# A change to a kernel

A Trainium2 kernel in raw Bass. Each change is traced through the code before it is run; then its result is given, and at the end why.

## The inputs

From the reference program:

~~~python
kernel_name = 'mk_lm_tower_d1_tok_ids1024_r4_3bb9a3'
~~~

The reference program's inputs, by name, type and shape:

~~~text
x: int32 [8, 256]
L0_tok_emb: float32 [7500, 256]
L0_tok_attn_w: float32 [4, 4, 256, 256]
L0_tok_attn_b: float32 [4, 4, 256]
L0_tok_ln_a: float32 [4, 2, 256]
L0_tok_ln_b: float32 [4, 2, 256]
L0_tok_w1: float32 [4, 256, 1024]
L0_tok_b1: float32 [4, 1024]
L0_tok_w2: float32 [4, 1024, 256]
L0_tok_b2: float32 [4, 256]
L0_tok_norm_a: float32 [256]
L0_tok_norm_b: float32 [256]
L0_attn_gamma: float32 [256]
L0_attn_w_qkv: float32 [256, 3072]
L0_attn_w_out: float32 [1024, 256]
L0_attn_pm_k: float32 [16, 16, 64]
L0_attn_pm_v: float32 [16, 16, 64]
L0_ffn_gate_w: float32 [256, 16]
L0_ffn_gate_b: float32 [16]
L0_ffn_ew1: float32 [16, 256, 512]
L0_ffn_ew3: float32 [16, 256, 512]
L0_ffn_ew2: float32 [16, 512, 256]
L0_ffn_sw1: float32 [2, 256, 512]
L0_ffn_sw3: float32 [2, 256, 512]
L0_ffn_sw2: float32 [2, 512, 256]
~~~

## The kernel

This version passes the check below. Parts that the changes do not touch are left out, as marked.

~~~python
import concourse.bass as bass
from concourse import mybir
from contextlib import ExitStack
import numpy as np
F32 = mybir.dt.float32
I32 = mybir.dt.int32
U32 = mybir.dt.uint32
ALU = mybir.AluOpType
ACT = mybir.ActivationFunctionType
AX = mybir.AxisListType
P = 128
B, S, D = 8, 256, 256
# ... lines 13 to 15 left out
L, H, DK, F, V = 4, 16, 16, 1024, 7500
# ... lines 17 to 19 left out
HEADS2, DH2, PM = 16, 64, 16
INNER = HEADS2 * DH2
CT = INNER // P
KEYS2 = PM + P
# ... lines 24 to 28 left out
NEG = float(np.finfo(np.float32).min)
# ... lines 30 to 45 left out
def embed_and_encoder(nc, io, h, wqkv, wout, s_w2):
    ctx = ExitStack()
    with ctx:
        sb = lambda name, shape, dt=F32: ctx.enter_context(nc.sbuf_tensor(name, shape, dt))
        pb = lambda name, shape: ctx.enter_context(nc.psum_tensor(name, shape, F32))
# ... lines 51 to 53 left out
        rows = [sb(f"rows{i}", [P, 3, D]) for i in range(2)]
# ... lines 55 to 57 left out
        ident = sb("ident", [P, P])
        qmask = sb("qmask", [P, STRIP])
        half = sb("half", [P, NT])
# ... lines 61 to 79 left out
        probs = [sb(f"probs{i}", [P, 2, S]) for i in range(8)]
        pts = [sb(f"pts{i}", [P, 2, NT, P]) for i in range(8)]
# ... lines 82 to 86 left out
        bank = [pb(f"bank{i}", [P, 512]) for i in range(8)]
        order, ring = [], [0]
        def use(u, b=None):
            if b is None:
                b = ring[0] % 4
                ring[0] += 1
            order.append((u, b))
# ... lines 94 to 103 left out
        for g in range(1, 9):
# ... lines 105 to 108 left out
            for j in range(4):
                u = 4 * (g - 1) + j
                use((u // 16, "pt", u % 16), 4 + u % 2)
# ... lines 112 to 143 left out
        def acquire(pe, t, u):
            b, use = place[u]
            pe.wait_ge(s_free[b], t * USES[b] + use + 1)
            return bank[b]
        def filled(ins, u):
            ins.then_inc(s_full[place[u][0]], 1)
        def take(eng, t, u):
            b, use = place[u]
            eng.wait_ge(s_full[b], t * USES[b] + use + 1)
            return bank[b]
        def release(ins, u):
            ins.then_inc(s_free[place[u][0]], 1)
        def evacuated(eng, t, u):
            b, use = place[u]
            eng.wait_ge(s_free[b], t * USES[b] + use + 2)
# ... lines 159 to 165 left out
        def _(sp):
            sp.dma_start(idx[:], io["idx"]).then_inc(s_idx, 16)
            sp.dma_start(pe_sb[:], io["pe"]).then_inc(s_const, 16)
            sp.dma_start(ident[:], io["ident"]).then_inc(s_const, 16)
            sp.dma_start(qmask[:], io["qmask"]).then_inc(s_const, 16)
            for l in range(L):
# ... lines 172 to 175 left out
                sp.dma_start(rows[l % 2][:], io["rows"][l].partition_broadcast(P)).then_inc(s_w[l % 2], 16)
# ... lines 177 to 183 left out
        def _(pool):
            nc.gpsimd.memset(half[:], 0.5).then_inc(sems["sd1_ready"], 1)
# ... lines 186 to 193 left out
            def root(T, k, a, t):
                T[f"var{k}_ready"].wait(pool, a + 1, t)
                nc.gpsimd.tensor_tensor(sd[a][:], mv[a][:, :, 1], half[:], ALU.pow).then_inc(sems[f"sd{k}_ready"], 1)
# ... lines 197 to 207 left out
        def _(pe):
            pe.wait_ge(s_const, 48)
            def transposed(t, u, src, T, ready, n):
                g = acquire(pe, t, u)
                T[ready].wait(pe, n, t)
                for k in range(KD):
                    for i in range(NT):
                        last = pe.transpose(g[:, k * S + i * P:k * S + i * P + P],
                                            src[:, i, k * P:(k + 1) * P], ident[:])
# ... lines 217 to 219 left out
            for l2, lp, p, t in turns(pe):
# ... lines 221 to 224 left out
                def feature_major(a, name, w):
                    g = acquire(pe, t, (a, name, 0))
# ... lines 227 to 231 left out
                def token_major(a, name, src, w, kt):
                    g = acquire(pe, t, (a, name, 0))
# ... lines 234 to 238 left out
                def scores(grp):
                    a = grp // 4
                    if grp % 4 == 0:
                        evacuated(pe, t, (a, "q", 0))
                        evacuated(pe, t, (a, "k", 0))
# ... lines 244 to 246 left out
                    for odd in range(2):
                        for j in range(4):
                            if not odd:
                                gs.append(acquire(pe, t, units[j]))
                            r = slice(32 * j, 32 * j + 32)
# ... lines 252 to 256 left out
                def turn_probs(u):
                    a, i = divmod(u, 16)
                    g = acquire(pe, t, (a, "pt", i))
                    evacuated(pe, t, (a, "S", i))
                    for x in range(2):
                        for kb in range(NT):
                            last = pe.transpose(g[:, (NT * x + kb) * P:(NT * x + kb + 1) * P], probs[u % 8][:, x, kb * P:(kb + 1) * P], ident[:])
                    filled(last, (a, "pt", i))
                def pv(grp):
                    a = grp // 4
                    if grp % 4 == 0:
                        acquire(pe, t, (a, "o", 0))
                    for j in (2, 3):
                        evacuated(pe, t, (a, "pt", 4 * (grp % 4) + j))
                    qt, c = (grp % 4) // 2, grp % 2
                    for x in range(2):
                        for kb in range(NT):
                            for j in range(4):
                                out = bank[6 + a][32 * j:32 * j + 32, c * S + qt * P:c * S + (qt + 1) * P]
                                last = pe.matmul(out, v[a][:, kb, 4 * c + j, x, :], pts[(4 * grp + j) % 8][:, x, kb, :],
# ... lines 277 to 279 left out
                def ffn_up(a, i):
                    evacuated(pe, t, (a, "y2T", 0))
                    g = acquire(pe, t, (a, "w1", i))
# ... lines 283 to 288 left out
                def ffn_down(a):
                    g = acquire(pe, t, (a, "w2", 0))
                    for i in range(NT):
                        for f in range(FT):
                            if i == 0 and f % 2 == 0:
                                evacuated(pe, t, (a, "w1", f // 2))
# ... lines 295 to 297 left out
                def qkv(a):
                    evacuated(pe, t, (a, "yT", 0))
# ... lines 300 to 304 left out
                def project_out(a):
                    evacuated(pe, t, (a, "o", 0))
# ... lines 307 to 311 left out
                for grp in range(1, 9):
# ... lines 313 to 316 left out
                    for j in range(4):
                        turn_probs(4 * (grp - 1) + j)
# ... lines 319 to 338 left out
        def _(act):
            for l2, lp, p, t in turns(act):
# ... lines 341 to 343 left out
                def y_out(a, name, ln):
                    u = (a, name, 0)
                    g = take(act, t, u)
# ... lines 347 to 350 left out
                    release(last, u)
                def exps(u):
                    a, i = divmod(u, 16)
                    un = (a, "S", i)
                    T["max_ready"].wait(act, u + 1)
                    g = bank[place[un][0]]
                    qt, c, j = i // 8, (i // 4) % 2, i % 4
                    for x in range(2):
                        col = qt * H + 8 * c + 2 * j + x
                        last = nc.scalar.activation(probs[u % 8][:, x, :], g[:, x * S:(x + 1) * S], ACT.Exp,
                                                    bias=nmax[a][:, col:col + 1], accum_out=rsum[a][:, col:col + 1])
                    release(last, un)
                def copy_pt(u):
                    un = (u // 16, "pt", u % 16)
                    g = take(act, t, un)
                    release(nc.scalar.activation(pts[u % 8][:], g[:].rearrange("p (x k s) -> p x k s", x=2, k=NT), ACT.Copy), un)
                def r_out(a):
                    u = (a, "rT", 0)
                    g = take(act, t, u)
                    release(nc.scalar.activation(rT[a][:], g[:], ACT.Copy), u)
                def relu(a, i):
                    u = (a, "w1", i)
                    g = take(act, t, u)
# ... lines 374 to 377 left out
                    release(last, u)
                def k_out(a):
                    u = (a, "k", 0)
                    g = take(act, t, u)
# ... lines 382 to 384 left out
                    release(last, u)
# ... lines 386 to 392 left out
                for grp in range(1, 9):
                    for j in range(4):
# ... lines 395 to 398 left out
                        if j % 2:
                            copy_pt(4 * (grp - 1) + j)
# ... lines 401 to 408 left out
        def _(dve):
# ... lines 410 to 460 left out
            for l2, lp, p, t in turns(dve):
# ... lines 462 to 467 left out
                def q_out(a):
                    u = (a, "q", 0)
                    g = take(dve, t, u)
# ... lines 471 to 475 left out
                    release(last, u)
                def v_out(a):
                    u = (a, "v", 0)
                    g = take(dve, t, u)
                    gv = g[:].rearrange("p (i n x d) -> p i n x d", i=NT, x=2, d=DK)
                    bv = rows[lp][:, R_BV, :].rearrange("p (n x d) -> p n x d", x=2, d=DK)
# ... lines 482 to 485 left out
                    release(last, u)
                def row_max(u):
                    a, i = divmod(u, 16)
                    g = take(dve, t, (a, "S", i))
                    qt, c, j = i // 8, (i // 4) % 2, i % 4
                    col = qt * H + 8 * c + 2 * j
                    nc.vector.tensor_reduce(nmax[a][:, col:col + 2], g[:].rearrange("p (x s) -> p x s", x=2),
                                            AX.X, ALU.max, negate=True).then_inc(sems["max_ready"], 1)
                def copy_pt(u):
                    un = (u // 16, "pt", u % 16)
                    g = take(dve, t, un)
                    release(nc.vector.tensor_copy(pts[u % 8][:], g[:].rearrange("p (x k s) -> p x k s", x=2, k=NT)), un)
                def recips(a):
                    evacuated(dve, t, (a, "S", 15))
# ... lines 500 to 503 left out
                def o_norm(a):
                    evacuated(dve, t, (a, "rT", 0))
                    g = take(dve, t, (a, "o", 0))
                    release(nc.vector.tensor_tensor(oT[a][:].rearrange("p k s -> p (k s)"), g[:],
                                                    rT[a][:].rearrange("p k s -> p (k s)"), ALU.mult), (a, "o", 0))
                def residual(a, name, row):
                    u = (a, name, 0)
                    g = take(dve, t, u)
                    ins = nc.vector.tensor_tensor(h[:, 2 * p + a], h[:, 2 * p + a], g[:].rearrange("p (i d) -> p i d", i=NT), ALU.add)
                    release(ins, u)
                    evacuated(dve, t, u)
                    return nc.vector.tensor_tensor(h[:, 2 * p + a], h[:, 2 * p + a],
                                                   rows[lp][:, row:row + 1, :].to_broadcast((P, NT, D)), ALU.add)
                def relu(a, i):
                    u = (a, "w1", i)
                    g = take(dve, t, u)
# ... lines 520 to 523 left out
                    release(last, u)
# ... lines 525 to 533 left out
                for grp in range(1, 9):
                    for j in range(4):
                        if grp < 8:
                            row_max(4 * grp + j)
                        if j % 2:
                            copy_pt(4 * (grp - 1) + j - 1)
# ... lines 540 to 563 left out
                residual_add(1, "w2", R_B2)
                chain.whole()
def windowed_attention(nc, io, h, wqkv, wout, s_w2):
    ctx = ExitStack()
    with ctx:
        sb = lambda name, shape, dt=F32: ctx.enter_context(nc.sbuf_tensor(name, shape, dt))
        pb = lambda name, shape: ctx.enter_context(nc.psum_tensor(name, shape, F32))
        sem = lambda name: ctx.enter_context(nc.semaphore(name))
        ident = sb("w_ident", [P, P])
        mask = sb("mask", [P, 1, KEYS2])
# ... lines 574 to 580 stand in the diff
        mv2 = [sb(f"w_mv2{a}", [P, NT, 2]) for a in range(2)]
        sd = [sb(f"w_sd{a}", [P, NT]) for a in range(2)]
        sd2 = [sb(f"w_sd2{a}", [P, NT]) for a in range(2)]
        den = [sb(f"w_den{a}", [P, NT]) for a in range(2)]
        rstd = [sb(f"w_rstd{a}", [P, NT]) for a in range(2)]
        yn = [sb(f"w_yn{a}", [P, NT, D]) for a in range(2)]
        yT = [sb(f"w_yT{a}", [P, KD, S]) for a in range(2)]
        qT = [sb(f"w_qT{a}", [P, CT, S]) for a in range(2)]
        kT = [sb(f"w_kT{a}", [P, CT, NT, KEYS2]) for a in range(2)]
        v = [sb(f"w_v{a}", [P, NT, INNER]) for a in range(2)]
# ... lines 591 to 598 stand in the diff
        scratch = sb("w_scratch", [P, 17])
        bank = [pb(f"w_bank{i}", [P, 512]) for i in range(8)]
        NEXT = 1
        second = [(1, n, i, 0) for n in "qkv" for i in range(4)]
        first = [(0, n, i, NEXT) for n in "qkv" for i in range(4)]
        between = {(0, 3): second[:3]}
        for g in range(1, 4):
            for x, j in enumerate((0, 2, 3)):
                between[g, j] = [second[3 * g + x]]
        between[4, 0] = [(0, "yT", 0, NEXT)]
# ... lines 609 to 612 left out
        between[8, 1] = [first[9]]
        tail = first[10:]
        order, ring = [], [0]
        def use(u, b=None):
            if b is None:
                b = ring[0] % 4
                ring[0] += 1
            order.append((u, b))
        for g in range(9):
            if g < 8:
# ... lines 623 to 633 stand in the diff
                    use(tuple(u), 4 + n if g == 0 else None)
        use((1, "o", 3), 7)
        use((1, "rT", 3))
        for *u, _ in tail:
            use(tuple(u))
        use((1, "wo", 0))
        ahead_units = [tuple(u[:3]) for key in sorted(between) for u in between[key] if u[3]]
        ahead_units += [tuple(u[:3]) for u in tail]
        place = {u: (b, sum(c == b for _, c in order[:n])) for n, (u, b) in enumerate(order)}
        USES = [sum(c == b for _, c in order) for b in range(8)]
        made = lambda part, u: part == "turn" or (u in ahead_units) == (part == "before")
        made_on = {(part, b): [place[u][1] for u, c in order if c == b and made(part, u)] + [USES[b]]
                   for part in ("before", "turn", "last") for b in range(8)}
        assert not any(made_on["last", b][0] for b in range(8))
        part = ["before"]
        def base(u, t):
            return (t if u in ahead_units else t + 1) * USES[place[u][0]]
        def signals(u):
            b, use = place[u]
            uses = made_on[part[0], b]
# ... lines 654 to 667 left out
        def acquire(pe, t, u):
            b, use = place[u]
            pe.wait_ge(s_free[b], base(u, t) + use + 1)
            return bank[b]
        def filled(ins, u):
            ins.then_inc(s_full[place[u][0]], signals(u))
        def take(eng, t, u):
            b, use = place[u]
            eng.wait_ge(s_full[b], base(u, t) + use + 1)
            return bank[b]
        def release(ins, u):
            ins.then_inc(s_free[place[u][0]], signals(u))
        def evacuated(eng, t, u):
            b, use = place[u]
            eng.wait_ge(s_free[b], base(u, t) + use + 2)
        def turns(eng):
            with eng.Fori(0, PAIRS - 1) as t:
                part[0] = "turn"
                yield t, False
            part[0] = "last"
            yield PAIRS - 1, True
            part[0] = "before"
        block = ctx.enter_context(nc.Block())
        @block.sync
        def _(sp):
            for dst, src in ((ident[:], io["ident"]), (mask[:], io["mask"]), (normab[:], io["normab"].partition_broadcast(P)),
                             (gamma[:], io["gamma"]), (pmk[:], io["pmk"]), (pmv[:], io["pmv"])):
                sp.dma_start(dst, src).then_inc(s_const, 16)
        @block.gpsimd
        def _(pool):
# ... lines 698 to 700 left out
            with pool.Fori(0, PAIRS) as t:
                T = tallies(t)
                for k in range(4):
                    a, second = divmod(k, 2)
                    T["var_ready"].wait(pool, k + 1)
                    if not second:
                        ins = nc.gpsimd.tensor_tensor(sd[a][:], mv[a][:, :, 1], expo[:, 0, :], ALU.pow)
                    else:
                        ins = nc.gpsimd.tensor_tensor(sd2[a][:], den[a][:], expo[:, 1, :], ALU.pow)
                    ins.then_inc(sems["sd_ready"], 1)
        @block.tensor
        def _(pe):
            pe.wait_ge(s_const, 16 * NCONST)
            pe.wait_ge(s_w2, 32)
            def project(u, t):
# ... lines 716 to 718 left out
                if n == "yT":
                    g = acquire(pe, t, u)
                    tallies(t)["yn_ready"].wait(pe, 1 + a)
                    for k in range(KD):
                        for i in range(NT):
                            last = pe.transpose(g[:, k * S + i * P:k * S + i * P + P],
                                                yn[a][:, i, k * P:(k + 1) * P], ident[:])
                    return filled(last, u)
                if n == "q" and i == 0:
                    evacuated(pe, t, (a, "yT", 0))
                g = acquire(pe, t, u)
# ... lines 730 to 735 left out
                else:
                    w, half = divmod(i, 2)
                    for k in range(KD):
                        last = pe.matmul(g[:], yT[a][:, k, w * P:(w + 1) * P],
                                         wqkv[:, k, 2 * INNER + half * 512:2 * INNER + (half + 1) * 512],
                                         start=(k == 0), stop=(k == KD - 1))
                filled(last, u)
            def project_out(a, t):
                u = (a, "wo", 0)
                g = acquire(pe, t, u)
                evacuated(pe, t, (a, "o", 2))
                evacuated(pe, t, (a, "o", 3))
# ... lines 748 to 754 left out
            for t, final in turns(pe):
                T = tallies(t)
                def scores(grp):
                    a, w = grp // 4, (grp % 4) // 2
                    units = [(a, "S", 4 * (grp % 4) + j) for j in range(4)]
                    gs = []
                    for x in range(2):
                        for j in range(4):
                            if not x:
                                gs.append(acquire(pe, t, units[j]))
                            c = 2 * (2 * (grp % 2) + j // 2) + x
                            r = slice(64 * (j % 2), 64 * (j % 2) + 64)
                            last = pe.matmul(gs[j][:, x * KEYS2:(x + 1) * KEYS2], qT[a][r, c, w * P:(w + 1) * P],
# ... lines 768 to 794 stand in the diff
                    g = acquire(pe, t, u)
                    T["rb_ready"].wait(pe, grp + 1)
                    for m in range(4):
                        last = pe.transpose(g[:, m * P:(m + 1) * P], rb[grp % 2][:, 2 * m:2 * m + 2, :], ident[:])
                    filled(last, u)
                def fill(units):
                    for *u, ahead in units:
                        if not (ahead and final):
                            project(tuple(u), t + ahead)
                for grp in range(9):
# ... lines 805 to 812 stand in the diff
                            r_T(grp - 2)
                        fill(between.get((grp, j), ()))
                pv(7)
                r_T(7)
                fill(tail)
                project_out(1, t)
        @block.scalar
        def _(act):
            act.wait_ge(s_const, 16 * NCONST)
            def evacuate(u, t):
                a, n, i = u
                if n == "yT":
                    g = take(act, t, u)
                    for k in range(KD):
                        last = nc.scalar.activation(yT[a][:, k, :], g[:, k * S:(k + 1) * S], ACT.Copy, scale=gamma[:, k:k + 1])
                    release(last, u)
                if n == "q":
                    g = take(act, t, u)
                    release(nc.scalar.activation(qT[a][:, 2 * i:2 * i + 2, :], g[:].rearrange("p (x s) -> p x s", x=2),
                                                 ACT.Copy, scale=float(DH2 ** -0.5)), u)
                if n == "v" and i % 2 == 0:
                    g = take(act, t, u)
                    release(nc.scalar.activation(v[a][:, i // 2, 0:512], g[:], ACT.Copy), u)
            for u in ahead_units:
                evacuate(u, 0)
            for t, final in turns(act):
                T = tallies(t)
                def fill(units):
                    for *u, ahead in units:
                        if not (ahead and final):
                            evacuate(tuple(u), t + ahead)
                def exps(u):
                    a, i = divmod(u, 16)
                    un = (a, "S", i)
                    T["max_ready"].wait(act, u + 1)
                    g = bank[place[un][0]]
# ... lines 849 to 862 stand in the diff
                    release(nc.scalar.activation(rT[grp % 2][:], g[:].rearrange("p (m s) -> p m s", m=4), ACT.Copy), u)
                for grp in range(9):
# ... lines 865 to 875 stand in the diff
                r_out(7)
                fill(tail)
        @block.vector
        def _(dve):
            for i in range(8):
                nc.vector.memset(scratch[:, i:i + 1], 0.0).then_inc(s_free[i], made_on["before", i][0] + 1)
                if made_on["before", i][0]:
                    nc.vector.memset(scratch[:, 9 + i:10 + i], 0.0).then_inc(s_full[i], made_on["before", i][0])
            dve.wait_ge(s_const, 16 * NCONST)
            for a in range(2):
                last = nc.vector.tensor_copy(kT[a][:, :, 0, 0:PM], pmk[:, :, 0, :])
                last = nc.vector.tensor_copy(kT[a][:, :, 1, 0:PM], pmk[:, :, 0, :])
# ... lines 888 to 943 left out
            def evacuate(u, t):
                a, n, i = u
                if n == "k":
                    g = take(dve, t, u)
                    release(nc.vector.tensor_copy(kT[a][:, 2 * i:2 * i + 2, :, PM:],
                                                  g[:].rearrange("p (x w s) -> p x w s", x=2, w=2)), u)
                if n == "v" and i % 2:
                    g = take(dve, t, u)
                    release(nc.vector.tensor_copy(v[a][:, i // 2, 512:], g[:]), u)
                if n == "wo":
                    g = take(dve, t, u)
                    release(nc.vector.tensor_tensor(h[:, 2 * t + a], h[:, 2 * t + a], g[:].rearrange("p (i d) -> p i d", i=NT), ALU.add), u)
# ... lines 956 to 962 left out
            for t, final in turns(dve):
# ... lines 964 to 973 left out
                            evacuate(tuple(u), t + ahead)
                def mask_scores(u):
                    a, i = divmod(u, 16)
                    g = take(dve, t, (a, "S", i))
                    gv = g[:, 0:2 * KEYS2].rearrange("p (x s) -> p x s", x=2)
                    link(nc.vector.tensor_tensor(gv, gv, mask[:].to_broadcast((P, 2, KEYS2)), ALU.add))
                def row_max(u):
                    a, i = divmod(u, 16)
                    after()
                    g = bank[place[(a, "S", i)][0]]
# ... lines 984 to 994 stand in the diff
                    link(nc.vector.reciprocal(rinv[a][:, 8 * i:8 * i + 8], rsum[a][:, 8 * i:8 * i + 8]))
                    after()
                    nc.vector.tensor_copy(rb[grp % 2][:], rinv[a][:, 8 * i:8 * i + 8].rearrange("p (n x) -> p n x", x=1)
                                          .to_broadcast((P, 8, DH2))).then_inc(sems["rb_ready"], 1)
                def o_norm(grp):
                    a, w, half = grp // 4, (grp % 4) // 2, grp % 2
                    evacuated(dve, t, (a, "rT", grp % 4))
                    g = take(dve, t, (a, "o", grp % 4))
                    release(nc.vector.tensor_tensor(oT[a][:, 4 * half:4 * half + 4, w * P:(w + 1) * P],
                                                    g[:].rearrange("p (m s) -> p m s", m=4), rT[grp % 2][:],
                                                    ALU.mult), (a, "o", grp % 4))
                for grp in range(9):
                    if grp < 8:
                        for j in range(4):
# ... lines 1009 to 1020 stand in the diff
                    if grp >= 2:
                        o_norm(grp - 2)
                o_norm(7)
                fill(tail)
                evacuate((1, "wo", 0), t)
                if not final:
                    chain.whole()
class Ring:
    def __init__(self, banks, full, free, order):
        assert len(order) % len(banks) == 0
        self.banks, self.full, self.free = banks, full, free
        self.uses = len(order) // len(banks)
        self.place = {u: (i % len(banks), i // len(banks)) for i, u in enumerate(order)}
    def acquire(self, pe, t, u):
        b, use = self.place[u]
        pe.wait_ge(self.free[b], t * self.uses + use + 1)
        return self.banks[b]
    def filled(self, ins, u):
        ins.then_inc(self.full[self.place[u][0]], 1)
    def take(self, eng, t, u):
        b, use = self.place[u]
        eng.wait_ge(self.full[b], t * self.uses + use + 1)
        return self.banks[b]
    def release(self, ins, u):
        ins.then_inc(self.free[self.place[u][0]], 1)
    def evacuated(self, eng, t, u):
        b, use = self.place[u]
        eng.wait_ge(self.free[b], t * self.uses + use + 2)
# ... lines 1049 to 1055 left out
class ExpertLoads:
    def __init__(self, io, XS, sb, sem):
        self.io, self.XS = io, XS
        self.we = [sb(f"we{a}", [P, 6 * HID]) for a in range(2)]
        self.rows = [sb(f"xrows{a}", [P, -(-CAP // P), D]) for a in range(2)]
# ... lines 1061 to 1068 left out
    def places(self, sp, e, a):
        full = CAP // P
        src = self.XS.rearrange("(e r) d -> e r d", e=E)[e]
        sp.dma_start(self.rows[a][:, 0:full, :], src[:, 0:full * P, :].rearrange("e (i p) d -> p (e i) d", p=P)).then_inc(self.s_rows[a], 16)
        sp.dma_start(self.rows[a][0:CAP - full * P, full, :], src[:, full * P:, :].rearrange("e r d -> (e r) d")).then_inc(self.s_rows[a], 16)
def mixture(nc, io, h):
# ... lines 1075 to 1077 left out
    with ExitStack() as ctx:
        sb = lambda name, shape, dt=F32: ctx.enter_context(nc.sbuf_tensor(name, shape, dt))
        x_all = sb("x_all", [P, T16, D])
        ident = sb("m_ident", [P, P])
        zeros = sb("zeros", [P, 4, D])
# ... lines 1083 to 1085 left out
        loads = ExpertLoads(io, XS, sb, lambda name: ctx.enter_context(nc.semaphore(name)))
        with ExitStack() as c2:
# ... lines 1088 to 1093 left out
            gate(nc, io, h, x_all, xT, ident, zeros, XS, YS, s_zero, shared, s_shared, keys, pick, wsel)
            shared_and_slots(nc, io, h, x_all, xT, ident, XS, s_zero, shared, s_shared, keys, pick, slot_u, loads)
        experts(nc, io, h, ident, YS, wsel, slot_u, loads)
def gate(nc, io, h, x_all, xT, ident, zeros, XS, YS, s_zero, shared, s_shared, keys, pick, wsel):
    ctx = ExitStack()
    T16 = B * NT
    with ctx:
        sb = lambda name, shape, dt=F32: ctx.enter_context(nc.sbuf_tensor(name, shape, dt))
# ... lines 1102 to 1130 left out
        def _(sp):
            sp.dma_start(ident[:], io["ident"]).then_inc(s_const, 16)
# ... lines 1133 to 1137 left out
            for r in range(0, E * CAP, 4 * P):
                sp.dma_start(XS[r:r + 4 * P, :].rearrange("(p r) d -> p r d", r=4), zeros[:]).then_inc(s_zero, 16)
            sp.dma_start(YS[E * CAP:, :], zeros[0:1, 0, :]).then_inc(s_zero, 16)
        @block.gpsimd
        def _(pool):
            nc.gpsimd.memset(zeros[:], 0.0).then_inc(s_zero, 1)
# ... lines 1144 to 1150 left out
        def _(pe):
            pe.wait_ge(s_const, 64)
            with pe.Fori(0, PAIRS) as t:
                for a in range(2):
                    g = ring.acquire(pe, t, (a, "xT"))
                    pe.wait_ge(s_xn, 2 * t + a + 1)
                    for k in range(KD):
                        for i in range(NT):
                            last = pe.transpose(g[:, k * S + i * P:k * S + i * P + P], xn[a][:, i, k * P:(k + 1) * P], ident[:])
                    ring.filled(last, (a, "xT"))
                for a in range(2):
                    g = ring.acquire(pe, t, (a, "lg"))
                    ring.evacuated(pe, t, (a, "xT"))
# ... lines 1164 to 1169 left out
        def _(act):
            with act.Fori(0, PAIRS) as t:
                for a in range(2):
                    g = ring.take(act, t, (a, "xT"))
                    gv = g[:].rearrange("p (k s) -> p k s", k=KD)
                    nc.scalar.activation(xs[a][:], gv, ACT.Copy)
                    ring.release(nc.scalar.activation(xT[:, :, bass.ds((2 * t + a) * S, S)], gv, ACT.Copy), (a, "xT"))
                for a in range(2):
                    g = ring.take(act, t, (a, "lg"))
                    ring.release(nc.scalar.activation(logit[:, bass.ds((2 * t + a) * NT, NT), :],
                                                      g[:, 0:NT * E].rearrange("p (i e) -> p i e", i=NT), ACT.Copy), (a, "lg"))
            act.wait_ge(s_lsub, 1)
            nc.scalar.activation(lexp[:], work[:], ACT.Exp).then_inc(s_lexp, 1)
        @block.vector
        def _(dve):
# ... lines 1185 to 1187 left out
            with dve.Fori(0, PAIRS) as t:
# ... lines 1189 to 1209 left out
                for a in range(2):
# ... lines 1211 to 1214 left out
                    ring.acquire(dve, t, (a, "xT"))
# ... lines 1216 to 1248 left out
def shared_and_slots(nc, io, h, x_all, xT, ident, XS, s_zero, shared, s_shared, keys, pick, slot_u, loads):
# ... lines 1250 to 1252 left out
    with ctx:
        sb = lambda name, shape, dt=F32: ctx.enter_context(nc.sbuf_tensor(name, shape, dt))
        sem = lambda name: ctx.enter_context(nc.semaphore(name))
        same = sb("same", [P, P])
        before = sb("before", [P, P])
# ... lines 1258 to 1299 left out
        def _(sp):
            for dst, src in ((same, "same"), (before, "before"), (bits, "bits"), (base, "base")):
                sp.dma_start(dst[:], io[src]).then_inc(s_const, 16)
            for a in range(2):
                loads.up(sp, slice(a, a + 1), a)
                loads.down(sp, slice(a, a + 1), a)
            sp.wait_ge(loads.s_scat, 16 * TOPK * T16)
            for a in range(2):
                loads.places(sp, slice(a, a + 1), a)
# ... lines 1309 to 1317 left out
        def _(pe):
            kv = keys[:].rearrange("p (x t) e -> p x (t e)", x=2)
            for x in range(2):
                last = pe.transpose(sps[:, x * P:(x + 1) * P], kv[:, x, :], ident[:])
# ... lines 1322 to 1324 left out
            def turn(t, between):
                for a in range(2):
                    for i in range(UP):
                        u = (a, "up", i)
                        e, m = divmod(i, HT)
                        g = ring.acquire(pe, t, u)
# ... lines 1331 to 1337 left out
                for a in range(2):
                    u = (a, "down", 0)
                    g = ring.acquire(pe, t, u)
                    ring.evacuated(pe, t, (a, "up", UP - 1))
                    for i in range(NT):
                        for k in range(UP):
                            e, m = divmod(k, HT)
# ... lines 1345 to 1355 left out
            def sums(n):
# ... lines 1357 to 1363 left out
                if n == 13:
                    pe.wait_ge(s_tail, 4)
                    for x in range(2):
                        last = pe.transpose(sps[:, x * P:(x + 1) * P], slots[:, x, :], ident[:])
# ... lines 1368 to 1372 left out
        def _(act):
            with act.Fori(0, PAIRS) as t:
                for a in range(2):
                    for i in range(UP):
                        n = a * UP + i
                        g = ring.take(act, t, (a, "up", i))
                        if n >= 4:
                            prev = (n - 4) // UP, "up", (n - 4) % UP
                            ring.evacuated(act, t, prev)
                        nc.scalar.activation(silu[n % 4][:], g[:, 0:S], ACT.Silu).then_inc(s_silu, 1)
        @block.vector
        def _(dve):
# ... lines 1385 to 1398 left out
            def turn(t, between):
                for a in range(2):
                    for i in range(UP):
# ... lines 1402 to 1404 left out
                        ring.release(nc.vector.tensor_tensor(gT[a][:, i, :], g[:, S:2 * S], silu[(a * UP + i) % 4][:], ALU.mult), u)
                        between(a * UP + i)
                for a in range(2):
# ... lines 1408 to 1410 left out
                    g = ring.take(dve, t, u)
                    ring.release(nc.vector.scalar_tensor_tensor(out=h[:, 2 * t + a], in0=g[:].rearrange("p (i d) -> p i d", i=NT),
# ... lines 1413 to 1479 left out
def experts(nc, io, h, ident, YS, wsel, slot_u, loads):
# ... lines 1481 to 1485 left out
    with ctx:
        sb = lambda name, shape, dt=F32: ctx.enter_context(nc.sbuf_tensor(name, shape, dt))
        sem = lambda name: ctx.enter_context(nc.semaphore(name))
        we, rows, s_rows = loads.we, loads.rows, loads.s_rows
# ... lines 1490 to 1496 left out
        back = [sb(f"back{k}", [P, T16, D]) for k in range(TOPK)]
# ... lines 1498 to 1509 left out
        def _(sp):
            with sp.Fori(0, TURNS - 1) as t:
                nxt = [bass.ds(2 * t + 2 + a, 1) for a in range(2)]
                for a in range(2):
                    ring.take(sp, t, (a, "xT", 1))
                    loads.places(sp, nxt[a], a)
                for a in range(2):
                    ring.take(sp, t, (a, "up", 2 * HT - 1))
                    loads.up(sp, nxt[a], a)
                for a in range(2):
                    ring.take(sp, t, (a, "down", 1))
# ... lines 1521 to 1529 left out
        def _(pe):
            def rows_T(t, a):
                pe.wait_ge(s_rows[a], t * 32 + 32)
                for k in range(KD):
                    u = (a, "xT", k)
                    g = ring.acquire(pe, t, u)
                    for i in range(RT):
                        last = pe.transpose(g[:, i * P:i * P + ROWS[i]], rows[a][0:ROWS[i], i, k * P:(k + 1) * P],
                                            ident[0:ROWS[i], 0:ROWS[i]])
                    ring.filled(last, u)
            def turn(t, last_turn):
                for a in range(2):
                    pe.wait_ge(loads.s_up[a], t * 16 + 16)
                    for k in range(KD):
                        ring.evacuated(pe, t, (a, "xT", k))
                    for i in range(2 * HT):
                        m, x = divmod(i, 2)
                        u = (a, "up", i)
                        g = ring.acquire(pe, t, u)
# ... lines 1549 to 1555 left out
                for a in range(2):
                    pe.wait_ge(loads.s_down[a], t * 16 + 16)
                    ring.evacuated(pe, t, (a, "up", 2 * HT - 1))
                    for half in range(2):
                        u = (a, "down", half)
                        g = ring.acquire(pe, t, u)
                        for i in ((0, 1) if half == 0 else (2,)):
# ... lines 1563 to 1572 left out
        def _(act):
            def rows_out(t):
                for a in range(2):
                    u = (a, "xT", 0)
                    g = ring.take(act, t, u)
                    ring.release(nc.scalar.activation(xeT[a][:, 0, :], g[:, 0:CAP], ACT.Copy), u)
            def turn(t, last_turn):
                for a in range(2):
                    for m in range(HT):
                        n = a * HT + m
                        u = (a, "up", 2 * m)
                        g = ring.take(act, t, u)
                        if n >= 4:
                            ring.evacuated(act, t, ((n - 4) // HT, "up", 2 * ((n - 4) % HT) + 1))
                        ring.release(nc.scalar.activation(silu[n % 4][:], g[:, 0:CAP], ACT.Silu), u)
                if not last_turn:
                    rows_out(t + 1)
                for a in range(2):
                    e = 2 * t + a
                    dst = YS[0:E * CAP, :].rearrange("(e r) d -> e r d", e=E)[bass.ds(e, 1)]
                    ring.evacuated(act, t, (a, "down", 1))
# ... lines 1594 to 1604 left out
        def _(dve):
# ... lines 1606 to 1608 left out
            def rows_out(t):
                for a in range(2):
                    u = (a, "xT", 1)
                    g = ring.take(dve, t, u)
                    ring.release(nc.vector.tensor_copy(xeT[a][:, 1, :], g[:, 0:CAP]), u)
            def turn(t, last_turn):
                for a in range(2):
                    for m in range(HT):
                        u = (a, "up", 2 * m + 1)
                        ring.evacuated(dve, t, (a, "up", 2 * m))
                        g = ring.take(dve, t, u)
                        ring.release(nc.vector.tensor_tensor(gT[a][:, m, :], g[:, 0:CAP], silu[(a * HT + m) % 4][:], ALU.mult), u)
                if not last_turn:
                    rows_out(t + 1)
                for a in range(2):
                    u = (a, "down", 0)
                    g = ring.take(dve, t, u)
                    dve.wait_ge(s_stored, t * 64 + 1)
                    ring.release(nc.vector.tensor_copy(ye[a][:, 0:FULL, :], g[:].rearrange("p (i d) -> p i d", i=2)), u)
                    u = (a, "down", 1)
                    g = ring.take(dve, t, u)
                    ring.release(nc.vector.tensor_copy(ye[a][0:ROWS[-1], FULL, :], g[0:ROWS[-1], 0:D]), u)
# ... lines 1631 to 1644 left out
def build(nc, io):
    with ExitStack() as ctx:
        sb = lambda name, shape: ctx.enter_context(nc.sbuf_tensor(name, shape, F32))
        h = sb("h", [P, B, NT, D])
        with ExitStack() as c2:
            wqkv = c2.enter_context(nc.sbuf_tensor("wqkv", [P, KD, 3 * INNER], F32))
# ... lines 1651 to 1655 left out
def layout(x):
    g = {k: np.asarray(a) for k, a in x.items()}
    cut = lambda w: w.reshape(*w.shape[:-2], w.shape[-2] // P, P, w.shape[-1]).swapaxes(-3, -2)
    t = {}
    t["idx"] = g["x"].reshape(B, NT, P).transpose(2, 0, 1).reshape(P, B * NT)
    t["emb"] = g["L0_tok_emb"]
    aw, w1, w2 = cut(g["L0_tok_attn_w"]), cut(g["L0_tok_w1"]), cut(g["L0_tok_w2"])
    t["wtok"] = np.concatenate([aw.transpose(0, 2, 1, 3, 4).reshape(L, P, -1),
                                w1.reshape(L, P, -1), w2.reshape(L, P, -1)], axis=2)
    col = lambda w: w.reshape(L, -1, P).transpose(0, 2, 1)
    ab = g["L0_tok_attn_b"]
    t["cols"] = np.concatenate([col(g["L0_tok_ln_a"]), col(g["L0_tok_ln_b"]), col(ab[:, 0]), col(ab[:, 1]),
                                col(g["L0_tok_b1"])], axis=2)
    t["rows"] = np.stack([ab[:, 2], ab[:, 3], g["L0_tok_b2"]], axis=1)
    pos = np.arange(S, dtype=np.float32)[:, None]
    div = np.exp(np.arange(0, D, 2, dtype=np.float32) * -(np.log(10000.0) / D))
    pe = np.zeros((S, D), np.float32)
    pe[:, 0::2], pe[:, 1::2] = np.sin(pos * div), np.cos(pos * div)
    t["pe"] = pe.reshape(NT, P, D).transpose(1, 0, 2)
    t["ident"] = np.eye(P, dtype=np.float32)
    t["qmask"] = ((np.arange(P) // DK)[:, None] % STRIP == np.arange(STRIP)).astype(np.float32) * np.float32(DK ** -0.5)
    t["wqkv"], t["wout"] = cut(g["L0_attn_w_qkv"]), cut(g["L0_attn_w_out"])
# ... lines 1678 to 1684 stand in the diff
    t["gate_w"], t["gate_b"] = cut(g["L0_ffn_gate_w"]), g["L0_ffn_gate_b"].reshape(1, E)
    t["iota"] = np.arange(E, dtype=np.float32).reshape(1, E)
    e, t8 = np.arange(P) % E, np.arange(P) // E
    same = e[:, None] == e[None, :]
    t["same"] = same.astype(np.float32)
    t["before"] = (same & (t8[:, None] < t8[None, :])).astype(np.float32)
    t["bits"] = np.broadcast_to(np.array([-1] + [1 << (31 - i) for i in range(1, 32)] + [0], np.int32), (P, 33))
    t["base"] = (e * CAP - 1 - E * CAP).astype(np.float32).reshape(P, 1)
    kj = np.arange(KEYS2)[None, :] - PM
    t["mask"] = np.where((kj < 0) | (np.arange(P)[:, None] >= kj), 0.0, NEG).astype(np.float32).reshape(P, 1, KEYS2)
    return {k: np.ascontiguousarray(a) for k, a in t.items()}
OUT = ((B * S, D), "float32")
# ... lines 1697 to 1701 left out
def kernel(**inputs):
# ... lines 1703 to 1708 left out
    return r.results[0]["out_0"].reshape(B, S, D)
~~~

## The check

Each version is built for the chip and then run in the instruction-level simulator with its race detector on. The run must end, and the outputs must be finite and agree with the reference within bounds. A version can fail by a data race, a semaphore race, a deadlock, NaN or inf, wrong values, a read of memory that it has not written, or a refusal by the build. The simulator fills memory that was never written with NaN and refuses most reads of bytes that still belong to an earlier tile. The race detector takes semaphore waits and drains, with what follows from them, as order. Queue order serves between TensorE's matmuls and transposes, except in the row-tile case below; on another engine it does not order a compute instruction's write after an earlier compute instruction's read, whatever the distance. It also counts as data races, when nothing orders them, two engines on one PSUM bank and 32-partition quadrant, reads included; two matmuls from different row tiles of one tiling mode into one bank and quadrant; and two Pool instructions in which different Q7 cores both read or both write the same 16 partitions, the cores being counted from each operand's start partition. A wait on an engine's compute instruction covers its earlier compute instructions. Most reads of SBUF or PSUM bytes last written under another tensor's name are refused, padding included.

## Change 1, to the kernel above

~~~diff
--- before.py
+++ after.py
@@ -574,7 +574,7 @@
         normab = sb("normab", [P, 2, D])
         gamma = sb("gamma", [P, KD])
         pmk = sb("pmk", [P, CT, 1, PM])
-        pmv = sb("pmv", [PM, INNER])
+        pmv = sb("pmv", [P, INNER])
         expo = sb("expo", [P, 2, NT])
         stats = [sb(f"w_stats{a}", [P, NT, 6]) for a in range(2)]
         mv = [sb(f"w_mv{a}", [P, NT, 2]) for a in range(2)]
@@ -591,8 +591,8 @@
         nmax = [sb(f"w_nmax{a}", [P, NT * HEADS2]) for a in range(2)]
         rsum = [sb(f"w_rsum{a}", [P, NT * HEADS2]) for a in range(2)]
         rinv = [sb(f"w_rinv{a}", [P, NT * HEADS2]) for a in range(2)]
-        probs = [sb(f"w_probs{i}", [P, 2, KEYS2]) for i in range(8)]
-        pts = [sb(f"w_pts{i}", [P, 2, 2, P]) for i in range(8)]
+        probs = [sb(f"w_probs{i}", [P, KEYS2 // PM, 8, PM]) for i in range(2)]
+        pts = [sb(f"w_pts{i}", [P, 9, P]) for i in range(2)]
         rb = [sb(f"w_rb{i}", [P, 8, DH2]) for i in range(2)]
         rT = [sb(f"w_rT{i}", [P, 4, P]) for i in range(2)]
         oT = [sb(f"w_oT{a}", [P, CT, S]) for a in range(2)]
@@ -623,11 +623,11 @@
                 for j in range(4):
                     use((g // 4, "S", 4 * (g % 4) + j))
             for j in range(4):
-                if g >= 1:
-                    u = 4 * (g - 1) + j
-                    use((u // 16, "pt", u % 16), 4 + u % 2)
-                    if u >= 4 and u % 4 == 1:
-                        use(((u - 4) // 16, "o", ((u - 4) % 16) // 4), 6 + ((u - 4) // 4) % 2)
+                if g >= 1 and j < 3:
+                    u = 3 * (g - 1) + j
+                    use((u // 12, "pt", u % 12), 4 + u % 2)
+                if g >= 2 and j == 1:
+                    use(((g - 2) // 4, "o", (g - 2) % 4), 6 + (g - 2) % 2)
                 if g >= 2 and j == 2:
                     use(((g - 2) // 4, "rT", (g - 2) % 4))
                 for n, (*u, _) in enumerate(between.get((g, j), ())):
@@ -768,27 +768,30 @@
                                              kT[a][r, c, w, :], start=True, stop=True)
                             if x:
                                 filled(last, units[j])
-                def turn_probs(u):
-                    a, i = divmod(u, 16)
-                    g = acquire(pe, t, (a, "pt", i))[:].rearrange("p (x k s) -> p x k s", x=2, k=2)
-                    evacuated(pe, t, (a, "S", i))
-                    for x in range(2):
-                        pe.transpose(g[0:PM, x, 1, :], probs[u % 8][:, x, 0:PM], ident[:])
-                        last = pe.transpose(g[:, x, 0, :], probs[u % 8][:, x, PM:KEYS2], ident[:])
+                def turn_probs(grp, part):
+                    a, i = grp // 4, 3 * (grp % 4) + part
+                    g = acquire(pe, t, (a, "pt", i))
+                    if part < 2:
+                        evacuated(pe, t, (a, "S", 4 * (grp % 4) + 2 * part))
+                        evacuated(pe, t, (a, "S", 4 * (grp % 4) + 2 * part + 1))
+                        for n in range(4):
+                            last = pe.transpose(g[:, n * P:(n + 1) * P], probs[grp % 2][:, 1:, 4 * part + n, :], ident[:])
+                    else:
+                        last = pe.transpose(g[:, 0:P], probs[grp % 2][:, 0, :, :], ident[:])
                     filled(last, (a, "pt", i))
                 def pv(grp):
-                    a, w = grp // 4, (grp % 4) // 2
+                    a, w, half = grp // 4, (grp % 4) // 2, grp % 2
                     acquire(pe, t, (a, "o", grp % 4))
-                    for j in (2, 3):
-                        evacuated(pe, t, (a, "pt", 4 * (grp % 4) + j))
+                    for part in range(3):
+                        evacuated(pe, t, (a, "pt", 3 * (grp % 4) + part))
+                    o, pt = bank[6 + half], pts[grp % 2]
                     for m in range(4):
-                        x, js = m % 2, (2 * (m // 2), 2 * (m // 2) + 1)
-                        for rows, part in ((P, 0), (PM, 1)):
-                            for j in js:
-                                hd = 8 * (grp % 2) + 2 * m + j % 2
-                                val = (pmv if part else v[a][:, w, :])[:, hd * DH2:(hd + 1) * DH2]
-                                last = pe.matmul(bank[6 + grp % 2][64 * (j % 2):64 * (j % 2) + 64, m * P:(m + 1) * P], val,
-                                                 pts[(4 * grp + j) % 8][0:rows, x, part, :], start=(part == 0), stop=(part == 1))
+                        pe.matmul(o[:, m * P:(m + 1) * P], pmv[:, (4 * half + m) * P:(4 * half + m + 1) * P], pt[:, 8, :],
+                                  start=(m == 0), stop=False)
+                    for hl in range(8):
+                        hd, r = 8 * half + hl, slice(64 * (hl % 2), 64 * (hl % 2) + 64)
+                        last = pe.matmul(o[r, (hl // 2) * P:(hl // 2 + 1) * P], v[a][:, w, hd * DH2:(hd + 1) * DH2],
+                                         pt[:, hl, :], start=False, stop=True)
                     filled(last, (a, "o", grp % 4))
                 def r_T(grp):
                     u = (grp // 4, "rT", grp % 4)
@@ -805,8 +808,8 @@
                     if grp < 8:
                         scores(grp)
                     for j in range(4):
-                        if grp >= 1:
-                            turn_probs(4 * (grp - 1) + j)
+                        if grp >= 1 and j < 3:
+                            turn_probs(grp - 1, j)
                         if grp >= 2 and j == 1:
                             pv(grp - 2)
                         if grp >= 2 and j == 2:
@@ -849,14 +852,16 @@
                     base = (i // 2) * 4 + i % 2
                     for x in range(2):
                         col = base + 2 * x
-                        last = nc.scalar.activation(probs[u % 8][:, x, :], g[:, x * KEYS2:(x + 1) * KEYS2], ACT.Exp,
+                        last = nc.scalar.activation(probs[(u // 4) % 2][:, :, col % 8, :],
+                                                    g[:, x * KEYS2:(x + 1) * KEYS2].rearrange("p (b e) -> p b e", e=PM), ACT.Exp,
                                                     bias=nmax[a][:, col:col + 1], accum_out=rsum[a][:, col:col + 1])
                     release(last, un)
-                def copy_pt(u):
-                    un = (u // 16, "pt", u % 16)
-                    g = take(act, t, un)[:].rearrange("p (x k s) -> p x k s", x=2, k=2)
-                    nc.scalar.activation(pts[u % 8][0:PM, :, 1, :], g[0:PM, :, 1, :], ACT.Copy)
-                    release(nc.scalar.activation(pts[u % 8][:, :, 0, :], g[:, :, 0, :], ACT.Copy), un)
+                def copy_pt(grp, part):
+                    un = (grp // 4, "pt", 3 * (grp % 4) + part)
+                    g = take(act, t, un)
+                    n, to = (4, 4 * part) if part < 2 else (1, 8)
+                    release(nc.scalar.activation(pts[grp % 2][:, to:to + n, :],
+                                                 g[:, 0:n * P].rearrange("p (n s) -> p n s", n=n), ACT.Copy), un)
                 def r_out(grp):
                     u = (grp // 4, "rT", grp % 4)
                     g = take(act, t, u)
@@ -865,11 +870,11 @@
                     if grp < 8:
                         for j in range(4):
                             exps(4 * grp + j)
-                            if grp >= 1 and j == 2:
-                                copy_pt(4 * (grp - 1) + 1)
+                            if grp >= 1 and j in (1, 3):
+                                copy_pt(grp - 1, j - 1)
                     for j in range(4):
-                        if grp >= 1 and (j == 3 or j == 1 and grp == 8):
-                            copy_pt(4 * (grp - 1) + j)
+                        if grp == 8 and j in (0, 2):
+                            copy_pt(grp - 1, j)
                         if grp >= 2 and j == 2:
                             r_out(grp - 2)
                         fill(between.get((grp, j), ()))
@@ -984,11 +989,10 @@
                     base = (i // 2) * 4 + i % 2
                     nc.vector.tensor_reduce(nmax[a][:, base:base + 3:2], g[:, 0:2 * KEYS2].rearrange("p (x s) -> p x s", x=2),
                                             AX.X, ALU.max, negate=True).then_inc(sems["max_ready"], 1)
-                def copy_pt(u):
-                    un = (u // 16, "pt", u % 16)
-                    g = take(dve, t, un)[:].rearrange("p (x k s) -> p x k s", x=2, k=2)
-                    nc.vector.tensor_copy(pts[u % 8][0:PM, :, 1, :], g[0:PM, :, 1, :])
-                    release(nc.vector.tensor_copy(pts[u % 8][:, :, 0, :], g[:, :, 0, :]), un)
+                def copy_pt(grp):
+                    un = (grp // 4, "pt", 3 * (grp % 4) + 1)
+                    g = take(dve, t, un)
+                    release(nc.vector.tensor_copy(pts[grp % 2][:, 4:8, :], g[:].rearrange("p (n s) -> p n s", n=4)), un)
                 def recips(grp):
                     a, i = grp // 4, grp % 4
                     evacuated(dve, t, (a, "S", 4 * i + 3))
@@ -1009,12 +1013,12 @@
                             mask_scores(4 * grp + j)
                             row_max(4 * grp + j)
                             if grp >= 1 and j == 2:
-                                copy_pt(4 * (grp - 1))
+                                copy_pt(grp - 1)
                     if grp >= 1:
                         recips(grp - 1)
                     for j in range(4):
-                        if grp >= 1 and (j == 2 or j == 0 and grp == 8):
-                            copy_pt(4 * (grp - 1) + j)
+                        if grp == 8 and j == 1:
+                            copy_pt(grp - 1)
                         fill(between.get((grp, j), ()))
                         if (grp, j) in norm_at and not final:
                             norm_step(chain, t + 1, *norm_at[grp, j])
@@ -1678,7 +1682,10 @@
     t["gamma"] = g["L0_attn_gamma"].reshape(KD, P).T
     t["normab"] = np.stack([g["L0_tok_norm_a"], g["L0_tok_norm_b"]])
     t["pmk"] = g["L0_attn_pm_k"].reshape(CT, 2, PM, DH2).transpose(1, 3, 0, 2).reshape(P, CT, 1, PM)
-    t["pmv"] = g["L0_attn_pm_v"].transpose(1, 0, 2).reshape(PM, INNER)
+    pmv = np.zeros((8, PM, HEADS2, DH2), np.float32)
+    for n in range(HEADS2):
+        pmv[n % 8, :, n, :] = g["L0_attn_pm_v"][n]
+    t["pmv"] = pmv.reshape(P, INNER)
     ex = lambda p: [cut(g[f"L0_ffn_{p}w{i}"]) for i in (1, 3, 2)]
     t["experts"] = np.concatenate([w.reshape(E, P, -1) for w in ex("e")], axis=2)
     t["shared"] = np.concatenate([w.reshape(SHARED, P, -1) for w in ex("s")], axis=2).transpose(1, 0, 2)
~~~

### Trace

1. The diff, hunk by hunk:
 - `pmv` grows from `[PM, INNER]` to `[P, INNER]`.
 - `probs` becomes 2 slots of `[P, 9, 8, 16]`, and `pts` 2 slots of `[P, 9, P]`.
 - Placement uses 3 "pt" units per group on banks 4 and 5. "o" stays on banks 6 and 7.
 - PE `turn_probs` takes three parts. `pv` uses 4 full-width pmv matmuls and 8 v matmuls.
 - The PE loop runs `turn_probs` for j<3.
 - ACT `exps` writes head-strided blocks, and ACT copies parts 0 and 2.
 - DVE copies part 1.
 - `layout` builds a block-diagonal `pmv`.

2. Space per partition: `probs` was 8·2·144·4 = 9216 bytes and is 2·9·8·16·4 = 9216. `pts` was 8·4·128·4 = 16384 and is 2·9·128·4 = 9216. `pmv` was already charged on all partitions. Nothing grows.

3. Do the head indices agree? `scores` gives head 2c + j%2 = 8·(grp%2) + 4(j//2) + 2x + j%2. In `exps`, `col % 8` = 4(j//2) + j%2 + 2x, the same hl. Part 0 holds hl 0..3 (j = 0,1) and part 1 holds hl 4..7 (j = 2,3), which matches the waits on `4 * (grp % 4) + 2 * part` and the next one. The transpose of `probs[...][:, 1:, 4 * part + n, :]` flattens 8·16 = 128 columns, keys 16..143, in order. Part 2 gives row hl·16+e.

4. Does `pmv` match part 2? `pmv[n % 8, :, n, :]` puts head n at rows (n%8)·16..+15, columns 64n..+63. For half=1, m=2 the slice is columns 768..895, heads 12 and 13, nonzero rows 64..95: hl 4 and 5. Output partitions 0–63 take head 12 and 64–127 head 13, at columns 256..383. The v matmuls for hl=4,5 use r = 0–63 and 64–127 and the same columns. The zero rows meet finite exponentials, so they add nothing.

5. Is the accumulation in one bank sound with only one `start=(m == 0)`? The PSUM page of the Trainium skill states that such a matmul clears bits over the whole 2 KiB bank in the quadrants written. m=0 writes 128 partitions, so all four quadrants are cleared. m=1..3 find clear bits, overwrite and set them. The eight v matmuls then add, each exactly once per column and quadrant. All contract over 128 rows, so no two row tiles differ, and PE queue order serves.

6. Units per bank: u = 3(g-1)+j, bank 4+u%2. Group 0 has parts on banks 4,5,4; group 1 on 5,4,5. There are 24 units, 12 per bank, after (1,q,0) and (1,q,1) from `between[0, 3]`. PE acquires in that same order. "o" for g-2 stands at j==1 on 6+(g-2)%2, and `pv` writes `bank[6 + half]`: the same bank. `(1,"o",3)` is group 7, bank 7. `USES` and `made_on` are computed from `order`, so they follow.

7. Could `exps` overwrite `probs[g%2]` before `turn_probs(g-2)` has read it? That read is issued in PE iteration g-1, before `scores(g)`. ACT waits `max_ready`, DVE's maximum waits the filled S of group g, and a wait on PE covers earlier PE instructions. Groups 6 and 7 against the next turn's 0 and 1 have the same distance. Closed by `T["max_ready"].wait(act, u + 1)`.

8. Reading side: parts 0 and 1 wait for the releases of their S units, which come after both `exps` activations. Part 2 follows them on PE, so all eight heads of block 0 are written.

9. `pts[grp%2]` was last read by `pv(grp-2)` in PE iteration grp, j==1. The copies of grp take units that PE fills in iteration grp+1, so the `take` covers the read. DVE writes `[:, 4:8]`, ACT writes `[:, 0:4]` and `[:, 8]`: disjoint. `pv` waits for all three parts. For group 7, copies come at grp==8 (ACT j=0,2; DVE j=1), and `pv(7)` follows the loop.

10. Do ACT and DVE meet on one pt bank? Part 2 shares its bank with part 0 of the group, and the acquire needs part 0's release first. Part 2 writes and reads only columns 0..127, so no unwritten PSUM is read.

11. Could the earlier copies deadlock? DVE's part-1 copy at j==2 now precedes its `fill` calls and needs PE past `fill(between[grp,0])`. Take grp=2: PE fills S0..S3, runs part 0, then a B0 unit whose ring predecessor is S0, freed by `exps(8)`, which needs only `row_max(8)`. PE then runs part 1; its bank predecessor is group 0's part 2, copied by ACT in iteration 1. DVE proceeds.
 ACT's part-2 copy needs PE j==2: part 0's bank is freed by ACT after `exps(9)`, `pv(0)` has its copies, and a (grp,1) unit would need at most S1. No cycle shows.

12. A tighter place: at (4,0) PE projects yT of t+1 and waits `yn_ready`. If DVE made that yn only in iteration 4's later loop, DVE's part-1 copy would wait on PE and PE on DVE. Likewise q0 placed at (4,1) would hold ACT. `norm_at` and the remaining `between` entries are left out, so neither can be established. The printed (8,1) holds `first[9]`, so nine units come before it.
 For `wo` of a=0, r_T(3) runs at (5,2), so a unit needing `o_norm(3)` cannot have stood before that in the passing code.

13. Operand legality: the transpose source has free steps 128 and 1, within a 4-D pattern, and the passing `r_T` hands a 3-D source to `transpose`. The activation has equal `[P, 9, 16]` shapes in and out, and its accumulator adds fp32 results along the free dimension into one `[P, 1]`. The Trainium skill does not say how a two-level free pattern is summed, but the element stream is the same 144 values in the same order.

14. `rb`: `recips(grp-1)` overwrites a slot read by `r_T(grp-3)`. `o_norm(grp-3)` had already waited for that rT's evacuation, so the removed copies carried no needed wait. `pmv` is loaded whole by the same DMA under the unchanged `16 * NCONST` wait.

15. Weighing: no fault follows from the printed lines. The riskiest new access is the shared-bank accumulation in `pv`, closed by `start=(m == 0)` on a full 128-partition matmul. The remaining doubt is a slot or queue cycle through the unseen `norm_at` and `between` entries. The forecast is that the version passes.

Verdict before the run: it passes the check (chance of passing: 81 in 100).

### Result

The version was refused by the build.

~~~text
AssertionError: matmul: the stationary operand (lhsT) lowers to [[1152, 128], [128, 8], [1, 16]], which must be a [K, M] pattern with exactly one free dimension (got 3 dims including the partition dim); slice or rearrange lhsT so its free dims merge (the compiler back end: "RHS AP can only have one free dimension")
  line 1658, in build: windowed_attention(nc, io, h, wqkv, wout, s_w2)
  line 711, in windowed_attention: @block.tensor
  line 812, in _: turn_probs(grp - 1, j)
  line 778, in turn_probs: last = pe.transpose(g[:, n * P:(n + 1) * P], probs[grp % 2][:, 1:, 4 * part + n, :], ident[:])
~~~

## Trying a fix

The build stops at the first transpose of `turn_probs`, whose source is the stationary operand. In a slot of `[P, 9, 8, 16]` a partition row is 9·8·16 = 1152 elements. `probs[grp % 2][:, 1:, 4 * part + n, :]` takes eight key blocks 128 apart, each 16 contiguous elements: `[[1152, 128], [128, 8], [1, 16]]`. 128 is not 16, so the two free dimensions cannot merge. Step 13 wrongly took this for legal; `r_T` passes because its source merges. The new `probs` declaration sets the fault off. A repair that keeps these transposes must make one head's 128 keys a single stride, and also the 16 memory keys of eight heads. Key-major `[P, KEYS2, 8]` gives `[8, 128]` and `[1, 128]`. Blocks kept per head would leave part 2 unmergeable. The rows of `pmv` must then follow e·8+hl.

~~~diff
--- before.py
+++ after.py
@@ -592,5 +592,5 @@
         rsum = [sb(f"w_rsum{a}", [P, NT * HEADS2]) for a in range(2)]
         rinv = [sb(f"w_rinv{a}", [P, NT * HEADS2]) for a in range(2)]
-        probs = [sb(f"w_probs{i}", [P, KEYS2 // PM, 8, PM]) for i in range(2)]
+        probs = [sb(f"w_probs{i}", [P, KEYS2, 8]) for i in range(2)]
         pts = [sb(f"w_pts{i}", [P, 9, P]) for i in range(2)]
         rb = [sb(f"w_rb{i}", [P, 8, DH2]) for i in range(2)]
@@ -776,7 +776,7 @@
                         evacuated(pe, t, (a, "S", 4 * (grp % 4) + 2 * part + 1))
                         for n in range(4):
-                            last = pe.transpose(g[:, n * P:(n + 1) * P], probs[grp % 2][:, 1:, 4 * part + n, :], ident[:])
+                            last = pe.transpose(g[:, n * P:(n + 1) * P], probs[grp % 2][:, PM:, 4 * part + n], ident[:])
                     else:
-                        last = pe.transpose(g[:, 0:P], probs[grp % 2][:, 0, :, :], ident[:])
+                        last = pe.transpose(g[:, 0:P], probs[grp % 2][:, 0:PM, :], ident[:])
                     filled(last, (a, "pt", i))
                 def pv(grp):
@@ -853,6 +853,6 @@
                     for x in range(2):
                         col = base + 2 * x
-                        last = nc.scalar.activation(probs[(u // 4) % 2][:, :, col % 8, :],
-                                                    g[:, x * KEYS2:(x + 1) * KEYS2].rearrange("p (b e) -> p b e", e=PM), ACT.Exp,
+                        last = nc.scalar.activation(probs[(u // 4) % 2][:, :, col % 8],
+                                                    g[:, x * KEYS2:(x + 1) * KEYS2], ACT.Exp,
                                                     bias=nmax[a][:, col:col + 1], accum_out=rsum[a][:, col:col + 1])
                     release(last, un)
@@ -1683,7 +1683,7 @@
     t["normab"] = np.stack([g["L0_tok_norm_a"], g["L0_tok_norm_b"]])
     t["pmk"] = g["L0_attn_pm_k"].reshape(CT, 2, PM, DH2).transpose(1, 3, 0, 2).reshape(P, CT, 1, PM)
-    pmv = np.zeros((8, PM, HEADS2, DH2), np.float32)
+    pmv = np.zeros((PM, 8, HEADS2, DH2), np.float32)
     for n in range(HEADS2):
-        pmv[n % 8, :, n, :] = g["L0_attn_pm_v"][n]
+        pmv[:, n % 8, n, :] = g["L0_attn_pm_v"][n]
     t["pmv"] = pmv.reshape(P, INNER)
     ex = lambda p: [cut(g[f"L0_ffn_{p}w{i}"]) for i in (1, 3, 2)]
~~~

Every head source becomes 128 elements at step 8, and part 2 becomes 128 contiguous elements, so each has one free dimension. A slot stays at 144·8·4 = 4608 bytes. The rows of `pmv` match part 2, and no semaphore count moves. The `pmv` and `v` slices used as stationary operands are already contiguous. What the refusal may have hidden is the single `start=(m == 0)` in `pv`, or a cycle through the left-out `between` and `norm_at` entries; neither seems likely. Chance of passing: 82 in 100.

The patched version stopped with an error in the simulator.

~~~text
RuntimeError: I-3559: start=False matmul into w_bank6 outside an open accumulation group in that PSUM bank (none started, already stopped, or the data belongs to another group): missing start=True?
~~~

### A second try, on top of the first

The first fault is gone: every transpose was built, and the run now reaches a fault that the refusal hid. Instruction I-3559 is a `start=False` matmul into `w_bank6`, the "o" bank of even groups, and the simulator finds no open accumulation group for it. The new `pv` opens one group, with `pmv` for m=0, writes m=1 to 3 with `start=False` into columns which that matmul did not write, then gives each of eight `v` matmuls `stop=True` though only one group was started. hl=0 already stops partitions 0 to 63, and hl=2 returns there. The message does not say which applies. Step 5 argued from the chip's bits and missed this check. The repair gives each head's 64-partition, 128-column region its own start and stop, the shape that passed before.

~~~diff
--- before.py
+++ after.py
@@ -787,10 +787,10 @@
                     o, pt = bank[6 + half], pts[grp % 2]
                     for m in range(4):
-                        pe.matmul(o[:, m * P:(m + 1) * P], pmv[:, (4 * half + m) * P:(4 * half + m + 1) * P], pt[:, 8, :],
-                                  start=(m == 0), stop=False)
-                    for hl in range(8):
-                        hd, r = 8 * half + hl, slice(64 * (hl % 2), 64 * (hl % 2) + 64)
-                        last = pe.matmul(o[r, (hl // 2) * P:(hl // 2 + 1) * P], v[a][:, w, hd * DH2:(hd + 1) * DH2],
-                                         pt[:, hl, :], start=False, stop=True)
+                        for part in range(2):
+                            for hl in (2 * m, 2 * m + 1):
+                                hd, r = 8 * half + hl, slice(64 * (hl % 2), 64 * (hl % 2) + 64)
+                                val = (v[a][:, w, :] if part else pmv)[:, hd * DH2:(hd + 1) * DH2]
+                                last = pe.matmul(o[r, m * P:(m + 1) * P], val, pt[:, hl if part else 8, :],
+                                                 start=(part == 0), stop=(part == 1))
                     filled(last, (a, "o", grp % 4))
                 def r_T(grp):
~~~

Each region gets one starting `pmv` matmul and one stopping `v` matmul on identical partitions and columns. The two heads of a pair use different quadrants, and the next m starts only after both have stopped, so clearing bits loses no open sum. All operands keep 128 rows, and `last` remains the final matmul, so counts stay. `pmv` costs eight matmuls per group instead of four. The left-out `between` and `norm_at` entries keep a small deadlock risk. Chance of passing: 88 in 100.

The patched version passed the check.

The run confirms both repairs together: the key-major `probs` lets the kernel build, and regions with their own start and stop satisfy the simulator; the patched version was not run on a chip. The first patch cures the refusal. The second gives up the four full-width `pmv` matmuls per group for eight of 64 columns. The run does not show whether that narrowing was needed, or which `start=False` matmul was refused.

## Why change 1 failed

The rule that decides the build comes from the message: a stationary operand must lower to exactly one free dimension, once the free dims that can merge have merged (fp8 DoubleRow with its 3D pattern aside). In the kernel before the change, `probs[u % 8][:, x, PM:KEYS2]` was one contiguous run, and so was `probs[u % 8][:, x, 0:PM]`.

The second fault falls under the simulator's group check, which, as its own message puts it, refuses a `start=False` matmul outside an open accumulation group in its bank: none started, already stopped, or the data belongs to another group. Before the change, each 64-partition, 128-column region had its own `start=(part == 0)` and `stop=(part == 1)`. On the bits of the PSUM page that step 5 names, the single start would give the same sums, since m=0 clears the whole bank on all four quadrants and the stop flag has no observable effect. So the second patch changes no sum that those bits would give and only quiets the simulator's check.

On a chip. The build refuses this version, so no program exists and nothing reaches a chip.

The trace in hindsight. Step 13 went wrong: "within a 4-D pattern, and the passing `r_T` hands a 3-D source to `transpose`". It named the right operand and its steps, 128 and 1, then accepted them on the general pattern limit and a false precedent.

`rb` is `[P, 8, DH2]`, so `rb[grp % 2][:, 2 * m:2 * m + 2, :]` has free dims of step 64 count 2 and step 1 count 64, which merge into one run of 128. Every transpose source printed in the passing kernel merges into a single run, so none of them supported two free dims.

Step 3 said the slice "flattens 8·16 = 128 columns": that holds for the order of elements, not for the access pattern.

Step 15 picked out the shared-bank accumulation as the riskiest access and then closed it with `start=(m == 0)`. The first try's run stopped in that accumulation. Step 5 had followed the bits and not the start and stop pairs: one start, and eight stops on two partition halves. The same doubt, called unlikely in the first try's forecast, should have weighed more. The passing run of the patched version found no cycle of the kind that steps 11 and 12 feared.

To carry over. When a buffer feeding a TensorE transpose or a stationary operand is laid out anew, lower the slice to steps and counts and check that its free dims merge into one. A multi-dimensional slice elsewhere is a precedent only if its steps fail to merge in the same way. When matmuls are regrouped in a PSUM bank, also pair each region's start with its stop: sums that the written-bits would get right can still be refused by the simulator.
